# A change to a kernel

A Trainium2 kernel in raw Bass. Each change is traced through the code before it is run; then its result is given, and at the end why.

## The inputs

The reference program's inputs, by name, type and shape:

~~~text
x: float32 [32, 128, 128]
ctx_1024: float32 [32, 128, 128]
L0_attn_Wq: float32 [128, 1024]
L0_attn_Wk: float32 [128, 1024]
L0_attn_Wv: float32 [128, 1024]
L0_attn_Wo: float32 [1024, 128]
L0_attn_betas: float32 [1, 16, 1, 64]
L0_xattn_Wq: float32 [128, 128]
L0_xattn_Wk: float32 [128, 128]
L0_xattn_Wv: float32 [128, 128]
L0_ffn_Wg: float32 [128, 8]
L0_ffn_bg: float32 [8]
L0_ffn_W1: float32 [8, 128, 512]
L0_ffn_b1: float32 [8, 512]
L0_ffn_W2: float32 [8, 512, 128]
L0_ffn_b2: float32 [8, 128]
~~~

## The kernel

This version passes the check below. Parts that the changes do not touch are left out, as marked.

~~~python
from contextlib import ExitStack
import numpy as np
import concourse.bass as bass
from concourse import mybir
F32 = mybir.dt.float32
U32 = mybir.dt.uint32
ALU = mybir.AluOpType
ACT = mybir.ActivationFunctionType
X = mybir.AxisListType.X
P = 128
B = 32
D = 128
H = 16
SEG = 2
L = 64
DK = 64
C = 16
J = L // H
HF = C * DK
BANK = 512
EPS = 1e-5
SM_SCALE = 1.0 / np.sqrt(DK)
E = 8
HID = 512
FT = HID // P
G = 4
NG = B // G
def shape_constants():
    ident = np.eye(P, dtype=np.float32)
    tok = np.arange(P)
    head, seg = (tok % L) // J, tok // L
    same = head[:, None] == head[None, :]
    both = same.astype(np.float32)
    first = (same & (seg[:, None] == 0)).astype(np.float32)
    half = D // 2
    scale_vec = (np.arange(0, D, 2, dtype=np.float32) + np.float32(0.4 * D)) / np.float32(1.4 * D)
    pos = np.arange(P, dtype=np.float32)
    scale = scale_vec[None, :] ** (pos / np.float32(512.0))[:, None]
    freqs = np.float32(1.0) / np.float32(10000.0) ** (np.arange(half, dtype=np.float32) / np.float32(half))
    ang = pos[:, None] * freqs[None, :]
    sin, cos = np.sin(ang), np.cos(ang)
    tabs = []
    for s in (scale, np.float32(1.0) / scale):
        for t in (cos, sin):
            tabs.append(np.repeat(t * s, 2, axis=-1).T)
    diff = pos[None, :] - pos[:, None]
    decay = np.where(diff >= 0, np.float32(0.96875) ** np.maximum(diff, 0), 0.0)
    iota = np.tile(np.arange(E, dtype=np.float32), (P, 1))
    eye_sel = np.zeros((P, E * P), np.float32)
    for e in range(E):
        eye_sel[e, e * P:(e + 1) * P] = 1.0
    cols = [ident, both, first] + tabs + [decay, iota, eye_sel]
    return np.ascontiguousarray(np.concatenate(cols, axis=1).astype(np.float32))
CONST_AT = {}
_at = 0
for _n, _w in (("ident", P), ("both", P), ("first", P), ("qcos", P), ("qsin", P), ("kcos", P), ("ksin", P),
               ("decay", P), ("iota", E), ("eye_sel", E * P)):
    CONST_AT[_n] = (_at, _at + _w)
    _at += _w
NCONST = _at
def run_steps(eng, step, n):
    step(0, 0, True, False)
    step(0, 1, True, True)
    with eng.Fori(1, n // 2) as i:
        step(i, 0, True, True)
        step(i, 1, True, True)
    step(n // 2, 0, False, True)
def is_step(t, *values):
    return isinstance(t, int) and t in values
def norm_act(act, n, ready, sq_ready):
    act.wait_ge(ready, 3)
    act.activation(n["dev"][:, :], n["var"][:, :], ACT.Sqrt).then_inc(sq_ready, 1)
def norm_dve(dve, stats, n, ready, sq_ready):
    mean, var, rstd, tmp = (n[k][:, :] for k in ("mean", "var", "rstd", "tmp"))
# ... lines 75 to 96 left out
def attention_phase(nc, consts, const, r_all, stats, x, Wq, Wk, Wv, Wo, betas, scratch_qv, scratch_v):
    with ExitStack() as ctx:
        def sb(name, shape):
            return ctx.enter_context(nc.sbuf_tensor(name, shape, F32))
        def sem(name):
            return ctx.enter_context(nc.semaphore(name))
        def cst(name):
            return const[:, CONST_AT[name][0]:CONST_AT[name][1]]
        w_k, w_q, w_v = sb("w_k", [P, HF]), sb("w_q", [P, HF]), sb("w_v", [P, HF])
        w_o = sb("w_o", [DK, C, D])
        xT = sb("xT", [P, B + 1, P])
        x_cur = [sb(f"x_cur{i}", [P, P]) for i in range(2)]
# ... lines 109 to 131 left out
        banks = [ctx.enter_context(nc.psum_tensor(f"bank{i}", [P, BANK], F32)) for i in range(8)]
        proj_bank, turn_bank, score_bank, mix_bank = banks[0:2], banks[2:4], banks[4:6], banks[6:8]
        loaded = sem("loaded")
# ... lines 135 to 137 left out
        x_pad, x_staged = sem("x_pad"), sem("x_staged")
# ... lines 139 to 146 left out
        turned, qT_evac, kT_evac = sem("turned"), sem("qT_evac"), sem("kT_evac")
# ... lines 148 to 152 left out
        att_ready, att_evac = sem("att_ready"), sem("att_evac")
        out_ready, res_ready = sem("out_ready"), sem("res_ready")
        NLOAD = 6
        block = ctx.enter_context(nc.Block())
# ... lines 157 to 351 left out
        def _(act):
# ... lines 353 to 357 left out
            def step(half, p, one, two):
# ... lines 359 to 391 left out
                if two:
                    q = 1 - p
                    for f in range(4):
                        act.wait_ge(mem_ready, 4 * u + f + 1)
                        if f == 0 and not (isinstance(t, int) and t <= 2):
                            act.wait_ge(att_ready, 4 * (u - 1))
# ... lines 398 to 499 left out
def retention_phase(nc, const, r_all, stats, ctx_in, Wq, Wk, Wv):
    with ExitStack() as ctx:
        def sb(name, shape):
            return ctx.enter_context(nc.sbuf_tensor(name, shape, F32))
        def sem(name):
            return ctx.enter_context(nc.semaphore(name))
        def cst(name):
            return const[:, CONST_AT[name][0]:CONST_AT[name][1]]
# ... lines 508 to 511 left out
        norm = {n: sb("r_" + n, [P, B]) for n in ("mean", "var", "dev", "rstd", "tmp")}
# ... lines 513 to 520 left out
        names = ("x1t", "cxt", "q", "qr", "k", "kr", "score", "out")
        bank = {n: ctx.enter_context(nc.psum_tensor(f"r_{n}", [P, BANK], F32)) for n in names}
        w_loaded, rot_ready = sem("w_loaded"), sem("rot_ready")
        dev_in, dev_out = sem("dev_in"), sem("dev_out")
# ... lines 525 to 530 left out
        out_done, r_ready, bn_done, stats_done = sem("out_done"), sem("r_ready"), sem("bn_done"), sem("stats_done")
        block = ctx.enter_context(nc.Block())
        @block.sync
        def _(sp):
            sp.dma_start(wq[:, :], Wq).then_inc(w_loaded, 16)
            sp.dma_start(wk[:, :], Wk).then_inc(w_loaded, 16)
            sp.dma_start(wv[:, :], Wv).then_inc(w_loaded, 16)
            def step(half, p, one, two):
                t = 2 * half + p
                if one:
                    if not is_step(t, 0, 1):
                        sp.wait_ge(cx_turned, t - 1)
                    sp.dma_start(cx[p][:, :, :], ctx_in[bass.ds(G * t, G)].rearrange("b p d -> p b d")).then_inc(cx_loaded[p], 16)
            run_steps(sp, step, NG)
        @block.gpsimd
        def _(pool):
            def step(half, p, one, two):
                t = 2 * half + p
                if one:
                    pool.wait_ge(scaled, 4 * t + 2)
                    if not is_step(t, 0, 1):
                        pool.wait_ge(scored, t - 1)
                    pool.tensor_tensor(qh[p][:, :, :], q_cos[:, :, :], q_sin[:, :, :], ALU.add).then_inc(qh_ready, 1)
                    pool.wait_ge(scaled, 4 * t + 4)
                    pool.tensor_tensor(kh[p][:, :, :], k_cos[:, :, :], k_sin[:, :, :], ALU.add).then_inc(kh_ready, 1)
            run_steps(pool, step, NG)
# ... lines 557 to 609 left out
        def _(act):
            norm_act(act, norm, dev_in, dev_out)
            def step(half, p, one, two):
                t = 2 * half + p
                if one:
                    act.wait_ge(cx_turned, t + 1)
                    if not is_step(t, 0):
                        act.wait_ge(v_done, t)
                    act.activation(cxT[:, :, :], bank["cxt"][:, :].rearrange("p (g t) -> p g t", g=G), ACT.Copy).then_inc(cxT_evac, 1)
                    act.wait_ge(x1_turned, t + 1)
                    act.activation(x1T[:, :, :], bank["x1t"][:, :].rearrange("p (g t) -> p g t", g=G), ACT.Copy).then_inc(x1T_evac, 1)
                    act.wait_ge(v_done, t + 1)
                    if not is_step(t, 0, 1):
                        act.wait_ge(out_done, t - 1)
                    act.activation(vh[p][:, :, :], bank["x1t"][:, :].rearrange("p (g t) -> p g t", g=G), ACT.Copy).then_inc(v_evac, 1)
            run_steps(act, step, NG)
# ... lines 626 to 673 left out
def gate_phase(nc, const, r_all, stats, x2T, pick_w, Wg, bg):
    with ExitStack() as ctx:
        def sb(name, shape):
            return ctx.enter_context(nc.sbuf_tensor(name, shape, F32))
        def sem(name):
            return ctx.enter_context(nc.semaphore(name))
        def cst(name):
            return const[:, CONST_AT[name][0]:CONST_AT[name][1]]
        wg, bg_rep = sb("wg", [P, E]), sb("bg_rep", [P, E])
        norm = {n: sb("g_" + n, [P, B]) for n in ("mean", "var", "dev", "rstd", "tmp")}
        x2 = [sb(f"x2_{i}", [P, G, D]) for i in range(2)]
        x2T_cur = [sb(f"x2T_{i}", [P, G, P]) for i in range(2)]
        logits, ex, hot = (sb(n, [P, B, E]) for n in ("logits", "ex", "hot"))
        top, total, inv, index = (sb(n, [P, B]) for n in ("top", "total", "inv", "index"))
        turn = [ctx.enter_context(nc.psum_tensor(f"g_turn{i}", [P, BANK], F32)) for i in range(2)]
        logit_bank = [ctx.enter_context(nc.psum_tensor(f"g_logit{i}", [P, BANK], F32)) for i in range(2)]
        w_loaded, dev_in, dev_out = sem("g_w_loaded"), sem("g_dev_in"), sem("g_dev_out")
        x2_ready, x2_turned, x2T_evac, x2_kept = sem("x2_ready"), sem("x2_turned"), sem("x2T_evac"), sem("x2_kept")
        gated, logit_ready = sem("gated"), sem("logit_ready")
        done, exp_done = sem("gate_done"), sem("gate_exp")
        block = ctx.enter_context(nc.Block())
        @block.sync
        def _(sp):
            sp.dma_start(wg[:, :], Wg).then_inc(w_loaded, 16)
            sp.dma_start(bg_rep[:, :], bg.rearrange("(o e) -> o e", o=1).to_broadcast([P, E])).then_inc(w_loaded, 16)
        @block.tensor
        def _(pe):
            pe.wait_ge(w_loaded, 32)
            def step(half, p, one, two):
                t = 2 * half + p
                u = t - 1
                q = 1 - p
                if one:
                    pe.wait_ge(x2_ready, t + 1)
                    if not is_step(t, 0, 1):
                        pe.wait_ge(x2T_evac, t - 1)
                    for i in range(G):
                        last = pe.transpose(turn[p][:, i * P:(i + 1) * P], x2[p][:, i, :], cst("ident"))
                    last.then_inc(x2_turned, 1)
                if two:
                    pe.wait_ge(x2T_evac, u + 1)
                    if not is_step(t, 1, 2):
                        pe.wait_ge(logit_ready, u - 1)
                    for i in range(G):
                        last = pe.matmul(logit_bank[q][:, i * E:(i + 1) * E], x2T_cur[q][:, i, :], wg[:, :], start=True, stop=True)
                    last.then_inc(gated, 1)
            run_steps(pe, step, NG)
        @block.scalar
        def _(act):
            norm_act(act, norm, dev_in, dev_out)
            def step(half, p, one, two):
                t = 2 * half + p
                if one:
                    act.wait_ge(x2_turned, t + 1)
                    if not is_step(t, 0, 1):
                        act.wait_ge(gated, t - 1)
                        act.wait_ge(x2_kept, 2 * (t - 1))
                    act.activation(x2T_cur[p][:, :, :], turn[p][:, :].rearrange("p (g t) -> p g t", g=G), ACT.Copy).then_inc(x2T_evac, 1)
            run_steps(act, step, NG)
            act.wait_ge(done, 2)
            act.activation(ex[:, :, :], logits[:, :, :], ACT.Exp).then_inc(exp_done, 1)
        @block.gpsimd
        def _(pool):
            def step(half, p, one, two):
                t = 2 * half + p
                if one:
                    pool.wait_ge(x2_ready, t + 1)
                    pool.tensor_copy(r_all[:, bass.ds(G * t, G), :], x2[p][:, :, :]).then_inc(x2_kept, 1)
                    pool.wait_ge(x2T_evac, t + 1)
                    pool.tensor_copy(x2T[:, bass.ds(G * t, G), :], x2T_cur[p][:, :, :]).then_inc(x2_kept, 1)
            run_steps(pool, step, NG)
        @block.vector
        def _(dve):
            norm_dve(dve, stats, norm, dev_in, dev_out)
            dve.wait_ge(w_loaded, 32)
            def step(half, p, one, two):
                t = 2 * half + p
                u = t - 1
                q = 1 - p
                if one:
                    if not is_step(t, 0, 1):
                        dve.wait_ge(x2_turned, t - 1)
                        dve.wait_ge(x2_kept, 2 * (t - 1))
                    for i in range(G):
                        b = G * t + i
                        last = dve.tensor_scalar(x2[p][:, i, :], r_all[:, bass.ds(b, 1), :].rearrange("p o d -> p (o d)"),
                                                 norm["mean"][:, bass.ds(b, 1)], norm["rstd"][:, bass.ds(b, 1)], ALU.subtract, ALU.mult)
                    last.then_inc(x2_ready, 1)
                if two:
                    dve.wait_ge(gated, u + 1)
                    dve.tensor_tensor(logits[:, bass.ds(G * u, G), :], logit_bank[q][:, 0:G * E].rearrange("p (g e) -> p g e", e=E),
                                      bg_rep[:, :].unsqueeze(1).to_broadcast([P, G, E]), ALU.add).then_inc(logit_ready, 1)
            run_steps(dve, step, NG)
            def bc(t):
                return t[:, :].unsqueeze(2).to_broadcast([P, B, E])
# ... lines 769 to 788 left out
            dve.tensor_reduce(index[:, :], hot[:, :, :], X, ALU.min).then_inc(done, 1)
            dve.wait_ge(done, 10)
            dve.tensor_tensor(hot[:, :, :], bc(index), iota, ALU.is_equal).then_inc(done, 1)
            dve.wait_ge(done, 11)
            dve.tensor_tensor(pick_w[:, :, :], hot[:, :, :], bc(top), ALU.mult).then_inc(done, 1)
def dense_phase(nc, x2T, r_all, stats, pick_w, W1, b1, W2, b2, out):
    with ExitStack() as ctx:
        def sb(name, shape):
            return ctx.enter_context(nc.sbuf_tensor(name, shape, F32))
        def sem(name):
            return ctx.enter_context(nc.semaphore(name))
        w1, w2 = sb("w1", [P, E, HID]), sb("w2", [P, E, FT, D])
        b1c, b2r = sb("b1c", [P, E, FT]), sb("b2r", [P, E, D])
        hT = [sb(f"hT{i}", [P, FT, G * P]) for i in range(2)]
        y = sb("y", [P, G, D])
        norm = {n: sb("o_" + n, [P, B]) for n in ("mean", "var", "dev", "rstd", "tmp")}
        o = [sb(f"o_{i}", [P, G, D]) for i in range(2)]
        h_bank = [ctx.enter_context(nc.psum_tensor(f"h_bank{n}", [P, BANK], F32)) for n in range(4)]
        y_bank = [ctx.enter_context(nc.psum_tensor(f"y_bank{n}", [P, BANK], F32)) for n in range(2)]
        loaded, hid, act_done, y_ready, y_added = sem("e_loaded"), sem("hid"), sem("act_done"), sem("y_ready"), sem("y_added")
        y_kept, bn_done, stats_done = sem("y_kept"), sem("e_bn"), sem("e_stats")
        dev_in, dev_out, o_ready = sem("e_dev_in"), sem("e_dev_out"), sem("o_ready")
        stored = [sem(f"stored{i}") for i in range(2)]
        block = ctx.enter_context(nc.Block())
        @block.sync
        def _(sp):
            sp.dma_start(w1[:, :, :], W1.rearrange("e d h -> d e h")).then_inc(loaded, 16)
            sp.dma_start(w2[:, :, :, :], W2.rearrange("e (f p) d -> p e f d", p=P)).then_inc(loaded, 16)
            for e in range(E):
                sp.dma_start(b1c[:, e, :], b1[e:e + 1, :].rearrange("o (f p) -> p (o f)", p=P), allow_slow_non_contiguous=True).then_inc(loaded, 16)
            sp.dma_start(b2r[:, :, :], b2.rearrange("(o e) d -> o e d", o=1).to_broadcast([P, E, D])).then_inc(loaded, 16)
            for g in range(NG):
                sp.wait_ge(o_ready, g + 1)
                sp.dma_start(out[G * g:G * g + G].rearrange("b p d -> p b d"), o[g % 2][:, :, :]).then_inc(stored[g % 2], 16)
            for i in range(2):
                sp.wait_ge(stored[i], 16 * NG // 2)
        @block.tensor
        def _(pe):
            pe.wait_ge(loaded, 16 * (3 + E))
            with pe.Fori(0, NG) as g:
                def second(e):
                    pe.wait_ge(act_done, E * FT * g + FT * (e + 1))
                    if e >= 2:
                        pe.wait_ge(y_added, E * g + e - 1)
                    else:
                        pe.wait_ge(y_added, E * g)
                    for i in range(G):
                        for f in range(FT):
                            last = pe.matmul(y_bank[e % 2][:, i * P:(i + 1) * P], hT[e % 2][:, f, i * P:(i + 1) * P],
                                             w2[:, e, f, :], start=(f == 0), stop=(f == FT - 1))
                    last.then_inc(y_ready, 1)
                for e in range(E):
                    for f in range(FT):
                        pe.wait_ge(act_done, E * FT * g + max(FT * e + f - 3, 0))
                        pe.matmul(h_bank[f][:, :], w1[:, e, f * P:(f + 1) * P],
                                  x2T[:, bass.ds(G * g, G), :].rearrange("p g t -> p (g t)"), start=True, stop=True).then_inc(hid, 1)
                    if e:
                        second(e - 1)
                second(E - 1)
        @block.scalar
        def _(act):
            act.wait_ge(loaded, 16 * (3 + E))
            with act.Fori(0, NG) as g:
                for e in range(E):
                    for f in range(FT):
                        act.wait_ge(hid, E * FT * g + FT * e + f + 1)
                        act.wait_ge(y_ready, E * g + max(e - 1, 0))
                        act.activation(hT[e % 2][:, f, :], h_bank[f][:, :], ACT.Silu, bias=b1c[:, e, f:f + 1]).then_inc(act_done, 1)
            norm_act(act, norm, dev_in, dev_out)
        @block.vector
        def _(dve):
            dve.wait_ge(loaded, 16 * (3 + E))
            with dve.Fori(0, NG) as g:
                for e in range(E):
                    dve.wait_ge(y_ready, E * g + e + 1)
                    for i in range(G):
                        w = pick_w[:, bass.ds(G * g + i, 1), e:e + 1].rearrange("p o c -> p (o c)")
                        xb = r_all[:, bass.ds(G * g + i, 1), :].rearrange("p o d -> p (o d)")
                        last = dve.scalar_tensor_tensor(xb, y_bank[e % 2][:, i * P:(i + 1) * P], w, xb, ALU.mult, ALU.add)
                    last.then_inc(y_added, 1)
                    dve.wait_ge(y_added, E * g + e + 1)
                    for i in range(G):
                        w = pick_w[:, bass.ds(G * g + i, 1), e:e + 1].rearrange("p o c -> p (o c)")
                        xb = r_all[:, bass.ds(G * g + i, 1), :].rearrange("p o d -> p (o d)")
                        last = dve.scalar_tensor_tensor(xb, b2r[:, e, :], w, xb, ALU.mult, ALU.add)
                    last.then_inc(y_kept, 1)
                    dve.wait_ge(y_kept, E * g + e + 1)
                dve.wait_ge(loaded, 16 * (3 + E))
                for i in range(G):
                    last = dve.bn_stats(stats[:, bass.ds(G * g + i, 1), :].rearrange("p o d -> p (o d)"),
                                        r_all[:, bass.ds(G * g + i, 1), :].rearrange("p o d -> p (o d)"))
                last.then_inc(stats_done, 1)
            dve.wait_ge(stats_done, NG)
            norm_dve(dve, stats, norm, dev_in, dev_out)
            for g in range(NG):
                if g >= 2:
                    dve.wait_ge(stored[g % 2], 16 * (g // 2))
                for i in range(G):
                    b = G * g + i
                    last = dve.tensor_scalar(o[g % 2][:, i, :], r_all[:, b, :], norm["mean"][:, b:b + 1], norm["rstd"][:, b:b + 1], ALU.subtract, ALU.mult)
                last.then_inc(o_ready, 1)
def build(nc, x, context, Wq, Wk, Wv, Wo, betas, xWq, xWk, xWv, Wg, bg, W1, b1, W2, b2, consts, out):
    with ExitStack() as ctx:
        const = ctx.enter_context(nc.sbuf_tensor("const", [P, NCONST], F32))
        r_all = ctx.enter_context(nc.sbuf_tensor("r_all", [P, B, D], F32))
        stats = ctx.enter_context(nc.sbuf_tensor("stats", [P, B, 6], F32))
        scratch_qv = nc.dram_tensor("scratch_qv", (B, P, C, 3 * DK), F32, kind="Internal").ap()
        scratch_v = nc.dram_tensor("scratch_v", (B, P, C, DK), F32, kind="Internal").ap()
        attention_phase(nc, consts, const, r_all, stats, x, Wq, Wk, Wv, Wo, betas, scratch_qv, scratch_v)
        retention_phase(nc, const, r_all, stats, context, xWq, xWk, xWv)
        x2T = ctx.enter_context(nc.sbuf_tensor("x2T", [P, B, P], F32))
        pick_w = ctx.enter_context(nc.sbuf_tensor("pick_w", [P, B, E], F32))
        gate_phase(nc, const, r_all, stats, x2T, pick_w, Wg, bg)
        dense_phase(nc, x2T, r_all, stats, pick_w, W1, b1, W2, b2, out)
_NAMES = ["x", "ctx_1024", "L0_attn_Wq", "L0_attn_Wk", "L0_attn_Wv", "L0_attn_Wo", "L0_attn_betas",
          "L0_xattn_Wq", "L0_xattn_Wk", "L0_xattn_Wv", "L0_ffn_Wg", "L0_ffn_bg", "L0_ffn_W1", "L0_ffn_b1",
          "L0_ffn_W2", "L0_ffn_b2"]
def kernel(**inputs):
# ... lines 907 to 912 left out
    for name in _NAMES:
        a = _np.ascontiguousarray(inputs[name])
        arrays[f"in_{name}_dram"] = a
        args.append(nc.dram_tensor(f"in_{name}_dram", a.shape, _mybir.dt.from_np(a.dtype), kind="ExternalInput").ap())
    a = shape_constants()
    arrays["in_consts_dram"] = a
    args.append(nc.dram_tensor("in_consts_dram", a.shape, _mybir.dt.from_np(a.dtype), kind="ExternalInput").ap())
    args.append(nc.dram_tensor("out_0_dram", (B, P, D), F32, kind="ExternalOutput").ap())
# ... lines 921 to 924 left out
~~~

## The check

Each version is built for the chip and then run in the instruction-level simulator with its race detector on. The run must end, and the outputs must be finite and agree with the reference within bounds. A version can fail by a data race, a semaphore race, a deadlock, NaN or inf, wrong values, a read of memory that it has not written, or a refusal by the build. The simulator fills memory that was never written with NaN and refuses most reads of bytes that still belong to an earlier tile.

## Change 1, to the kernel above

~~~diff
--- before.py
+++ after.py
@@ -25,6 +25,7 @@
 FT = HID // P
 G = 4
 NG = B // G
+NT = B + E - 1
 def shape_constants():
     ident = np.eye(P, dtype=np.float32)
     tok = np.arange(P)
@@ -45,26 +46,34 @@
             tabs.append(np.repeat(t * s, 2, axis=-1).T)
     diff = pos[None, :] - pos[:, None]
     decay = np.where(diff >= 0, np.float32(0.96875) ** np.maximum(diff, 0), 0.0)
-    iota = np.tile(np.arange(E, dtype=np.float32), (P, 1))
-    eye_sel = np.zeros((P, E * P), np.float32)
-    for e in range(E):
-        eye_sel[e, e * P:(e + 1) * P] = 1.0
-    cols = [ident, both, first] + tabs + [decay, iota, eye_sel]
+    def row(values):
+        return np.tile(np.asarray(values, np.float32).reshape(1, -1), (P, 1))
+    iota = row(np.arange(E))
+    below = (tok[:, None] < tok[None, :]).astype(np.float32)
+    ones = np.ones((P, P), np.float32)
+    upto = row(np.arange(E)[None, :] <= np.arange(E)[:, None])
+    tile_at = row(np.arange(NT))
+    full = row(P * np.arange(B))
+    cols = [ident, both, first] + tabs + [decay, iota, below, ones, upto, tile_at, full]
     return np.ascontiguousarray(np.concatenate(cols, axis=1).astype(np.float32))
 CONST_AT = {}
 _at = 0
 for _n, _w in (("ident", P), ("both", P), ("first", P), ("qcos", P), ("qsin", P), ("kcos", P), ("ksin", P),
-               ("decay", P), ("iota", E), ("eye_sel", E * P)):
+               ("decay", P), ("iota", E), ("below", P), ("ones", P), ("upto", E * E),
+               ("tile_at", NT), ("full", B)):
     CONST_AT[_n] = (_at, _at + _w)
     _at += _w
 NCONST = _at
-def run_steps(eng, step, n):
-    step(0, 0, True, False)
-    step(0, 1, True, True)
-    with eng.Fori(1, n // 2) as i:
+def run_steps(eng, step, n, peeled=1):
+    for i in range(peeled):
+        step(i, 0, True, i > 0)
+        step(i, 1, True, True)
+    with eng.Fori(peeled, n // 2) as i:
         step(i, 0, True, True)
         step(i, 1, True, True)
-    step(n // 2, 0, False, True)
+    if n % 2:
+        step(n // 2, 0, True, True)
+    step(n // 2, n % 2, False, True)
 def is_step(t, *values):
     return isinstance(t, int) and t in values
 def norm_act(act, n, ready, sq_ready):
@@ -393,8 +402,6 @@
                     q = 1 - p
                     for f in range(4):
                         act.wait_ge(mem_ready, 4 * u + f + 1)
-                        if f == 0 and not (isinstance(t, int) and t <= 2):
-                            act.wait_ge(att_ready, 4 * (u - 1))
                         act.activation(lhs[q][DK:, :, 4 * f:4 * f + 4, :],
                                        mix_bank[f % 2][DK:, :].rearrange("p (n h k) -> p n h k", n=SEG, h=4), ACT.Copy).then_inc(mem_evac, 1)
                 if one:
@@ -497,7 +504,7 @@
                     dve.wait_ge(sq_summed, t + 1)
                     dve.reciprocal(sq_rec[:, :], sq_sum[:, :]).then_inc(sq_inv, 1)
             run_steps(dve, step, B)
-def retention_phase(nc, const, r_all, stats, ctx_in, Wq, Wk, Wv):
+def retention_phase(nc, const, r_all, stats, ctx_in, Wq, Wk, Wv, preload):
     with ExitStack() as ctx:
         def sb(name, shape):
             return ctx.enter_context(nc.sbuf_tensor(name, shape, F32))
@@ -518,9 +525,11 @@
         kh = [sb(f"kh{i}", [P, G, P]) for i in range(2)]
         vh = [sb(f"vh{i}", [P, G, D]) for i in range(2)]
         sc = sb("sc", [P, G, P])
+        zero = sb("zero", [P, D])
         names = ("x1t", "cxt", "q", "qr", "k", "kr", "score", "out")
         bank = {n: ctx.enter_context(nc.psum_tensor(f"r_{n}", [P, BANK], F32)) for n in names}
         w_loaded, rot_ready = sem("w_loaded"), sem("rot_ready")
+        zeroed, preloaded = sem("zeroed"), sem("preloaded")
         dev_in, dev_out = sem("dev_in"), sem("dev_out")
         cx_loaded = [sem(f"cx_loaded{i}") for i in range(2)]
         x1_ready, x1_turned, x1T_evac = sem("x1_ready"), sem("x1_turned"), sem("x1T_evac")
@@ -542,8 +551,15 @@
                         sp.wait_ge(cx_turned, t - 1)
                     sp.dma_start(cx[p][:, :, :], ctx_in[bass.ds(G * t, G)].rearrange("b p d -> p b d")).then_inc(cx_loaded[p], 16)
             run_steps(sp, step, NG)
+            sp.wait_ge(zeroed, 1)
+            for target, source in preload:
+                if source is None:
+                    source = zero[:, :].unsqueeze(1).to_broadcast([P, NT, D])
+                sp.dma_start(target, source).then_inc(preloaded, 16)
+            sp.wait_ge(preloaded, 16 * len(preload))
         @block.gpsimd
         def _(pool):
+            pool.memset(zero[:, :], 0.0).then_inc(zeroed, 1)
             def step(half, p, one, two):
                 t = 2 * half + p
                 if one:
@@ -671,7 +687,7 @@
                         dve.bn_stats(stats[:, bass.ds(G * u + i, 1), :].rearrange("p o d -> p (o d)"),
                                      r_all[:, bass.ds(G * u + i, 1), :].rearrange("p o d -> p (o d)"))
             run_steps(dve, step, NG)
-def gate_phase(nc, const, r_all, stats, x2T, pick_w, Wg, bg):
+def gate_phase(nc, const, r_all, stats, top, place, tile_expert, w1b, Wg, bg, b1, sorted_x):
     with ExitStack() as ctx:
         def sb(name, shape):
             return ctx.enter_context(nc.sbuf_tensor(name, shape, F32))
@@ -682,23 +698,35 @@
         wg, bg_rep = sb("wg", [P, E]), sb("bg_rep", [P, E])
         norm = {n: sb("g_" + n, [P, B]) for n in ("mean", "var", "dev", "rstd", "tmp")}
         x2 = [sb(f"x2_{i}", [P, G, D]) for i in range(2)]
-        x2T_cur = [sb(f"x2T_{i}", [P, G, P]) for i in range(2)]
+        x2T = [sb(f"x2T_{i}", [P, G, P]) for i in range(2)]
         logits, ex, hot = (sb(n, [P, B, E]) for n in ("logits", "ex", "hot"))
-        top, total, inv, index = (sb(n, [P, B]) for n in ("top", "total", "inv", "index"))
+        total, inv, index = (sb(n, [P, B]) for n in ("total", "inv", "index"))
+        b1_rows = sb("b1_rows", [E * FT, P])
+        count, upto_batch = sb("count", [P, B, E]), [sb(f"upto_batch{i}", [P, B, E]) for i in range(2)]
+        is_full, tiles, by_expert = sb("is_full", [P, E, B]), sb("tiles", [P, E]), sb("by_expert", [P, E, E])
+        tile_end, tile_start = sb("tile_end", [P, E]), sb("tile_start", [P, E])
+        after, expert_f = sb("after", [P, NT, E - 1]), sb("expert_f", [P, NT])
+        row_of, place_f = sb("row_of", [P, B, E]), sb("place_f", [P, B])
+        b1_bank = ctx.enter_context(nc.psum_tensor("b1_bank", [P, BANK], F32))
+        rank_bank = ctx.enter_context(nc.psum_tensor("rank_bank", [P, 2, B, E], F32))
         turn = [ctx.enter_context(nc.psum_tensor(f"g_turn{i}", [P, BANK], F32)) for i in range(2)]
         logit_bank = [ctx.enter_context(nc.psum_tensor(f"g_logit{i}", [P, BANK], F32)) for i in range(2)]
         w_loaded, dev_in, dev_out = sem("g_w_loaded"), sem("g_dev_in"), sem("g_dev_out")
         x2_ready, x2_turned, x2T_evac, x2_kept = sem("x2_ready"), sem("x2_turned"), sem("x2T_evac"), sem("x2_kept")
         gated, logit_ready = sem("gated"), sem("logit_ready")
         done, exp_done = sem("gate_done"), sem("gate_exp")
+        b1_turned, b1_kept = sem("b1_turned"), sem("b1_kept")
+        hot_ready, ranked, placed, scattered = sem("hot_ready"), sem("ranked"), sem("placed"), sem("scattered")
         block = ctx.enter_context(nc.Block())
         @block.sync
         def _(sp):
             sp.dma_start(wg[:, :], Wg).then_inc(w_loaded, 16)
             sp.dma_start(bg_rep[:, :], bg.rearrange("(o e) -> o e", o=1).to_broadcast([P, E])).then_inc(w_loaded, 16)
+            sp.dma_start(b1_rows[:, :], b1.rearrange("e (f p) -> (e f) p", p=P)).then_inc(w_loaded, 16)
         @block.tensor
         def _(pe):
-            pe.wait_ge(w_loaded, 32)
+            pe.wait_ge(w_loaded, 48)
+            pe.transpose(b1_bank[:, 0:E * FT], b1_rows[:, :], cst("ident")[0:E * FT, 0:E * FT]).then_inc(b1_turned, 1)
             def step(half, p, one, two):
                 t = 2 * half + p
                 u = t - 1
@@ -712,12 +740,14 @@
                     last.then_inc(x2_turned, 1)
                 if two:
                     pe.wait_ge(x2T_evac, u + 1)
-                    if not is_step(t, 1, 2):
-                        pe.wait_ge(logit_ready, u - 1)
                     for i in range(G):
-                        last = pe.matmul(logit_bank[q][:, i * E:(i + 1) * E], x2T_cur[q][:, i, :], wg[:, :], start=True, stop=True)
+                        last = pe.matmul(logit_bank[q][:, i * E:(i + 1) * E], x2T[q][:, i, :], wg[:, :], start=True, stop=True)
                     last.then_inc(gated, 1)
             run_steps(pe, step, NG)
+            pe.wait_ge(hot_ready, 1)
+            flat = hot[:, :, :].rearrange("p b e -> p (b e)")
+            pe.matmul(rank_bank[:, 0, :, :].rearrange("p b e -> p (b e)"), cst("below"), flat, start=True, stop=True)
+            pe.matmul(rank_bank[:, 1, :, :].rearrange("p b e -> p (b e)"), cst("ones"), flat, start=True, stop=True).then_inc(ranked, 1)
         @block.scalar
         def _(act):
             norm_act(act, norm, dev_in, dev_out)
@@ -727,8 +757,7 @@
                     act.wait_ge(x2_turned, t + 1)
                     if not is_step(t, 0, 1):
                         act.wait_ge(gated, t - 1)
-                        act.wait_ge(x2_kept, 2 * (t - 1))
-                    act.activation(x2T_cur[p][:, :, :], turn[p][:, :].rearrange("p (g t) -> p g t", g=G), ACT.Copy).then_inc(x2T_evac, 1)
+                    act.activation(x2T[p][:, :, :], turn[p][:, :].rearrange("p (g t) -> p g t", g=G), ACT.Copy).then_inc(x2T_evac, 1)
             run_steps(act, step, NG)
             act.wait_ge(done, 2)
             act.activation(ex[:, :, :], logits[:, :, :], ACT.Exp).then_inc(exp_done, 1)
@@ -739,13 +768,19 @@
                 if one:
                     pool.wait_ge(x2_ready, t + 1)
                     pool.tensor_copy(r_all[:, bass.ds(G * t, G), :], x2[p][:, :, :]).then_inc(x2_kept, 1)
-                    pool.wait_ge(x2T_evac, t + 1)
-                    pool.tensor_copy(x2T[:, bass.ds(G * t, G), :], x2T_cur[p][:, :, :]).then_inc(x2_kept, 1)
             run_steps(pool, step, NG)
+            pool.wait_ge(x2_kept, NG)
+            pool.wait_ge(placed, 1)
+            for b in range(B):
+                pool.indirect_dma_start(sorted_x, bass.IndirectOffsetOnAxis(ap=place[:, b:b + 1], axis=0),
+                                        r_all[:, b, :], None).then_inc(scattered, 16)
+            pool.wait_ge(scattered, 16 * B)
         @block.vector
         def _(dve):
             norm_dve(dve, stats, norm, dev_in, dev_out)
-            dve.wait_ge(w_loaded, 32)
+            dve.wait_ge(w_loaded, 48)
+            dve.wait_ge(b1_turned, 1)
+            dve.tensor_copy(w1b[:, :, HID:], b1_bank[:, 0:E * FT].rearrange("p (e f) -> p e f", f=FT)).then_inc(b1_kept, 1)
             def step(half, p, one, two):
                 t = 2 * half + p
                 u = t - 1
@@ -753,7 +788,7 @@
                 if one:
                     if not is_step(t, 0, 1):
                         dve.wait_ge(x2_turned, t - 1)
-                        dve.wait_ge(x2_kept, 2 * (t - 1))
+                        dve.wait_ge(x2_kept, t - 1)
                     for i in range(G):
                         b = G * t + i
                         last = dve.tensor_scalar(x2[p][:, i, :], r_all[:, bass.ds(b, 1), :].rearrange("p o d -> p (o d)"),
@@ -788,95 +823,214 @@
             dve.wait_ge(done, 9)
             dve.tensor_reduce(index[:, :], hot[:, :, :], X, ALU.min).then_inc(done, 1)
             dve.wait_ge(done, 10)
-            dve.tensor_tensor(hot[:, :, :], bc(index), iota, ALU.is_equal).then_inc(done, 1)
-            dve.wait_ge(done, 11)
-            dve.tensor_tensor(pick_w[:, :, :], hot[:, :, :], bc(top), ALU.mult).then_inc(done, 1)
-def dense_phase(nc, x2T, r_all, stats, pick_w, W1, b1, W2, b2, out):
+            dve.tensor_tensor(hot[:, :, :], bc(index), iota, ALU.is_equal).then_inc(hot_ready, 1)
+            dve.wait_ge(ranked, 1)
+            dve.tensor_copy(count[:, :, :], rank_bank[:, 1, :, :])
+            dve.tensor_copy(upto_batch[0][:, :, :], rank_bank[:, 1, :, :]).then_inc(done, 1)
+            n, shift, cur = 11, 1, 0
+            while shift < B:
+                a, z = upto_batch[cur], upto_batch[1 - cur]
+                dve.wait_ge(done, n)
+                dve.tensor_copy(z[:, 0:shift, :], a[:, 0:shift, :])
+                dve.tensor_tensor(z[:, shift:, :], a[:, shift:, :], a[:, 0:B - shift, :], ALU.add).then_inc(done, 1)
+                n, shift, cur = n + 1, 2 * shift, 1 - cur
+            upto, spare = upto_batch[cur], upto_batch[1 - cur]
+            dve.wait_ge(done, n)
+            dve.tensor_tensor(is_full[:, :, :], upto[:, B - 1, :].unsqueeze(2).to_broadcast([P, E, B]),
+                              cst("full").unsqueeze(1).to_broadcast([P, E, B]), ALU.is_gt).then_inc(done, 1)
+            dve.tensor_tensor(spare[:, :, :], upto[:, :, :], count[:, :, :], ALU.subtract).then_inc(done, 1)
+            dve.wait_ge(done, n + 1)
+            dve.tensor_reduce(tiles[:, :], is_full[:, :, :], X, ALU.add).then_inc(done, 1)
+            dve.wait_ge(done, n + 2)
+            dve.tensor_tensor(row_of[:, :, :], spare[:, :, :], rank_bank[:, 0, :, :], ALU.add).then_inc(done, 1)
+            dve.wait_ge(done, n + 3)
+            dve.tensor_tensor(by_expert[:, :, :], tiles[:, :].unsqueeze(1).to_broadcast([P, E, E]),
+                              cst("upto").rearrange("p (e f) -> p e f", f=E), ALU.mult).then_inc(done, 1)
+            dve.wait_ge(done, n + 5)
+            dve.tensor_reduce(tile_end[:, :], by_expert[:, :, :], X, ALU.add).then_inc(done, 1)
+            dve.wait_ge(done, n + 6)
+            dve.tensor_tensor(tile_start[:, :], tile_end[:, :], tiles[:, :], ALU.subtract).then_inc(done, 1)
+            dve.tensor_tensor(after[:, :, :], cst("tile_at").unsqueeze(2).to_broadcast([P, NT, E - 1]),
+                              tile_end[:, 0:E - 1].unsqueeze(1).to_broadcast([P, NT, E - 1]), ALU.is_ge).then_inc(done, 1)
+            dve.wait_ge(done, n + 7)
+            dve.scalar_tensor_tensor(row_of[:, :, :], tile_start[:, :].unsqueeze(1).to_broadcast([P, B, E]), float(P),
+                                     row_of[:, :, :], ALU.mult, ALU.add).then_inc(done, 1)
+            dve.wait_ge(done, n + 8)
+            dve.tensor_reduce(expert_f[:, :], after[:, :, :], X, ALU.add).then_inc(done, 1)
+            dve.wait_ge(done, n + 9)
+            dve.tensor_tensor(row_of[:, :, :], row_of[:, :, :], hot[:, :, :], ALU.mult).then_inc(done, 1)
+            dve.wait_ge(done, n + 11)
+            dve.tensor_reduce(place_f[:, :], row_of[:, :, :], X, ALU.add).then_inc(done, 1)
+            dve.tensor_copy(tile_expert[:, :], expert_f[:, :])
+            dve.wait_ge(done, n + 12)
+            dve.tensor_copy(place[:, :], place_f[:, :]).then_inc(placed, 1)
+def expert_phase(nc, const, w1b, w2, b2r, tile_expert, sorted_x, sorted_y):
     with ExitStack() as ctx:
         def sb(name, shape):
             return ctx.enter_context(nc.sbuf_tensor(name, shape, F32))
         def sem(name):
             return ctx.enter_context(nc.semaphore(name))
-        w1, w2 = sb("w1", [P, E, HID]), sb("w2", [P, E, FT, D])
-        b1c, b2r = sb("b1c", [P, E, FT]), sb("b2r", [P, E, D])
-        hT = [sb(f"hT{i}", [P, FT, G * P]) for i in range(2)]
-        y = sb("y", [P, G, D])
+        def two(name, shape):
+            return [sb(f"{name}{i}", shape) for i in range(2)]
+        def banks(name):
+            return [ctx.enter_context(nc.psum_tensor(f"{name}{i}", [P, BANK], F32)) for i in range(2)]
+        ident = const[:, CONST_AT["ident"][0]:CONST_AT["ident"][1]]
+        xs = sb("xs", [P, NT + 1, D])
+        x_cur, xT, w1_cur = two("e_x", [P, D]), two("e_xT", [P, P]), two("w1_cur", [P, HID + FT])
+        hT, y = two("hT", [P, FT, P]), two("y", [P, D])
+        turn_bank, y_bank = banks("e_turn"), banks("y_bank")
+        h_bank = [banks("h_bank_a"), banks("h_bank_b")]
+        cuts = (0, 3, 12, 24, NT)
+        x_loaded = [sem(f"xs_loaded{i}") for i in range(len(cuts) - 1)]
+        pad_done, x_staged, turned, xT_evac = sem("pad_done"), sem("e_x_staged"), sem("e_turned"), sem("e_xT_evac")
+        w1_staged, hid, hid_done = sem("w1_staged"), sem("hid"), sem("hid_done")
+        y_done, y_added = sem("y_done"), sem("y_added")
+        stored = [sem(f"y_stored{i}") for i in range(2)]
+        block = ctx.enter_context(nc.Block())
+        def expert_of(eng, t):
+            return eng.value_load(tile_expert[0:1, bass.ds(t, 1)], min_val=0, max_val=E - 1)
+        @block.sync
+        def _(sp):
+            rows = sorted_x.rearrange("(t p) d -> p t d", p=P)
+            for i, ready in enumerate(x_loaded):
+                a, z = cuts[i], cuts[i + 1]
+                sp.dma_start(xs[:, a:z, :], rows[:, a:z, :]).then_inc(ready, 16)
+            out_rows = sorted_y.rearrange("(t p) d -> p t d", p=P)
+            def step(half, p, one, two):
+                if two:
+                    u, q = 2 * half + p - 1, 1 - p
+                    sp.wait_ge(y_added, u + 1)
+                    sp.dma_start(out_rows[:, bass.ds(u, 1), :].rearrange("p o d -> p (o d)"), y[q][:, :]).then_inc(stored[q], 16)
+            run_steps(sp, step, NT)
+            sp.wait_ge(stored[0], 16 * ((NT + 1) // 2))
+            sp.wait_ge(stored[1], 16 * (NT // 2))
+        @block.gpsimd
+        def _(pool):
+            def stage(t, p):
+                if not is_step(t, 0, 1):
+                    pool.wait_ge(turned, t - 1)
+                pool.tensor_copy(x_cur[p][:, :], xs[:, bass.ds(t, 1), :].rearrange("p o d -> p (o d)")).then_inc(x_staged, 1)
+            pool.memset(xs[:, NT:NT + 1, :], 0.0).then_inc(pad_done, 1)
+            pool.wait_ge(pad_done, 1)
+            for ready in x_loaded:
+                pool.wait_ge(ready, 16)
+            stage(0, 0)
+            def step(half, p, one, two):
+                if one:
+                    stage(2 * half + p + 1, 1 - p)
+            run_steps(pool, step, NT)
+        @block.tensor
+        def _(pe):
+            def turn(t, p):
+                pe.wait_ge(x_staged, t + 1)
+                if not is_step(t, 0, 1):
+                    pe.wait_ge(xT_evac, t - 1)
+                pe.transpose(turn_bank[p][:, 0:P], x_cur[p][:, :], ident).then_inc(turned, 1)
+            turn(0, 0)
+            def step(half, p, one, two):
+                t = 2 * half + p
+                u, q = t - 1, 1 - p
+                if one:
+                    pe.wait_ge(w1_staged, t + 1)
+                    pe.wait_ge(xT_evac, t + 1)
+                    if not is_step(t, 0, 1):
+                        pe.wait_ge(hid_done, FT * (t - 1))
+                    for part in range(2):
+                        for f in range(FT // 2 * part, FT // 2 * (part + 1)):
+                            last = pe.matmul(h_bank[p][part][:, f * P:(f + 1) * P], w1_cur[p][:, f * P:(f + 1) * P], xT[p][:, :],
+                                             start=True, stop=True)
+                        last.then_inc(hid, 1)
+                    turn(t + 1, 1 - p)
+                if two:
+                    e = expert_of(pe, u)
+                    pe.wait_ge(hid_done, FT * (u + 1))
+                    if not one:
+                        pe.wait_ge(y_added, u - 1)
+                    for f in range(FT):
+                        last = pe.matmul(y_bank[q][:, 0:D], hT[q][:, f, :],
+                                         w2[:, bass.ds(e, 1), f, :].rearrange("p o d -> p (o d)"),
+                                         start=(f == 0), stop=(f == FT - 1))
+                    last.then_inc(y_done, 1)
+            run_steps(pe, step, NT)
+        @block.scalar
+        def _(act):
+            def step(half, p, one, two):
+                t = 2 * half + p
+                if one:
+                    for f in range(FT):
+                        part = f // (FT // 2)
+                        if f % (FT // 2) == 0:
+                            act.wait_ge(hid, 2 * t + part + 1)
+                        if f == 0 and not is_step(t, 0, 1):
+                            act.wait_ge(y_done, t - 1)
+                        act.activation(hT[p][:, f, :], h_bank[p][part][:, f * P:(f + 1) * P], ACT.Silu,
+                                       bias=w1_cur[p][:, HID + f:HID + f + 1]).then_inc(hid_done, 1)
+            run_steps(act, step, NT)
+        @block.vector
+        def _(dve):
+            def stage(t, p):
+                e = expert_of(dve, t)
+                if not is_step(t, 0, 1):
+                    dve.wait_ge(hid_done, FT * (t - 1))
+                dve.tensor_copy(w1_cur[p][:, :], w1b[:, bass.ds(e, 1), :].rearrange("p o d -> p (o d)")).then_inc(w1_staged, 1)
+            def evac(t, p):
+                dve.wait_ge(turned, t + 1)
+                dve.tensor_copy(xT[p][:, :], turn_bank[p][:, 0:P]).then_inc(xT_evac, 1)
+            stage(0, 0)
+            evac(0, 0)
+            def step(half, p, one, two):
+                t = 2 * half + p
+                u, q = t - 1, 1 - p
+                if one:
+                    if not is_step(t, NT - 1):
+                        stage(t + 1, 1 - p)
+                    evac(t + 1, 1 - p)
+                if two:
+                    e = expert_of(dve, u)
+                    dve.wait_ge(y_done, u + 1)
+                    if not is_step(t, 1, 2):
+                        dve.wait_ge(stored[q], 16 * (half if p == 1 else half - 1))
+                    dve.tensor_tensor(y[q][:, :], y_bank[q][:, 0:D], b2r[:, bass.ds(e, 1), :].rearrange("p o d -> p (o d)"),
+                                      ALU.add).then_inc(y_added, 1)
+            run_steps(dve, step, NT, peeled=2)
+def finish_phase(nc, r_all, stats, top, place, sorted_y, out):
+    with ExitStack() as ctx:
+        def sb(name, shape):
+            return ctx.enter_context(nc.sbuf_tensor(name, shape, F32))
+        def sem(name):
+            return ctx.enter_context(nc.semaphore(name))
+        y_tok = sb("y_tok", [P, B, D])
         norm = {n: sb("o_" + n, [P, B]) for n in ("mean", "var", "dev", "rstd", "tmp")}
         o = [sb(f"o_{i}", [P, G, D]) for i in range(2)]
-        h_bank = [ctx.enter_context(nc.psum_tensor(f"h_bank{n}", [P, BANK], F32)) for n in range(4)]
-        y_bank = [ctx.enter_context(nc.psum_tensor(f"y_bank{n}", [P, BANK], F32)) for n in range(2)]
-        loaded, hid, act_done, y_ready, y_added = sem("e_loaded"), sem("hid"), sem("act_done"), sem("y_ready"), sem("y_added")
-        y_kept, bn_done, stats_done = sem("y_kept"), sem("e_bn"), sem("e_stats")
-        dev_in, dev_out, o_ready = sem("e_dev_in"), sem("e_dev_out"), sem("o_ready")
-        stored = [sem(f"stored{i}") for i in range(2)]
+        gathered = [sem(f"gathered{g}") for g in range(NG)]
+        added, stats_done, dev_in, dev_out, o_ready = sem("f_added"), sem("f_stats"), sem("f_dev_in"), sem("f_dev_out"), sem("o_ready")
+        stored = [sem(f"o_stored{i}") for i in range(2)]
         block = ctx.enter_context(nc.Block())
+        @block.gpsimd
+        def _(pool):
+            for b in range(B):
+                pool.indirect_dma_start(y_tok[:, b, :], None, sorted_y,
+                                        bass.IndirectOffsetOnAxis(ap=place[:, b:b + 1], axis=0)).then_inc(gathered[b // G], 16)
         @block.sync
         def _(sp):
-            sp.dma_start(w1[:, :, :], W1.rearrange("e d h -> d e h")).then_inc(loaded, 16)
-            sp.dma_start(w2[:, :, :, :], W2.rearrange("e (f p) d -> p e f d", p=P)).then_inc(loaded, 16)
-            for e in range(E):
-                sp.dma_start(b1c[:, e, :], b1[e:e + 1, :].rearrange("o (f p) -> p (o f)", p=P), allow_slow_non_contiguous=True).then_inc(loaded, 16)
-            sp.dma_start(b2r[:, :, :], b2.rearrange("(o e) d -> o e d", o=1).to_broadcast([P, E, D])).then_inc(loaded, 16)
             for g in range(NG):
                 sp.wait_ge(o_ready, g + 1)
                 sp.dma_start(out[G * g:G * g + G].rearrange("b p d -> p b d"), o[g % 2][:, :, :]).then_inc(stored[g % 2], 16)
             for i in range(2):
                 sp.wait_ge(stored[i], 16 * NG // 2)
-        @block.tensor
-        def _(pe):
-            pe.wait_ge(loaded, 16 * (3 + E))
-            with pe.Fori(0, NG) as g:
-                def second(e):
-                    pe.wait_ge(act_done, E * FT * g + FT * (e + 1))
-                    if e >= 2:
-                        pe.wait_ge(y_added, E * g + e - 1)
-                    else:
-                        pe.wait_ge(y_added, E * g)
-                    for i in range(G):
-                        for f in range(FT):
-                            last = pe.matmul(y_bank[e % 2][:, i * P:(i + 1) * P], hT[e % 2][:, f, i * P:(i + 1) * P],
-                                             w2[:, e, f, :], start=(f == 0), stop=(f == FT - 1))
-                    last.then_inc(y_ready, 1)
-                for e in range(E):
-                    for f in range(FT):
-                        pe.wait_ge(act_done, E * FT * g + max(FT * e + f - 3, 0))
-                        pe.matmul(h_bank[f][:, :], w1[:, e, f * P:(f + 1) * P],
-                                  x2T[:, bass.ds(G * g, G), :].rearrange("p g t -> p (g t)"), start=True, stop=True).then_inc(hid, 1)
-                    if e:
-                        second(e - 1)
-                second(E - 1)
         @block.scalar
         def _(act):
-            act.wait_ge(loaded, 16 * (3 + E))
-            with act.Fori(0, NG) as g:
-                for e in range(E):
-                    for f in range(FT):
-                        act.wait_ge(hid, E * FT * g + FT * e + f + 1)
-                        act.wait_ge(y_ready, E * g + max(e - 1, 0))
-                        act.activation(hT[e % 2][:, f, :], h_bank[f][:, :], ACT.Silu, bias=b1c[:, e, f:f + 1]).then_inc(act_done, 1)
             norm_act(act, norm, dev_in, dev_out)
         @block.vector
         def _(dve):
-            dve.wait_ge(loaded, 16 * (3 + E))
-            with dve.Fori(0, NG) as g:
-                for e in range(E):
-                    dve.wait_ge(y_ready, E * g + e + 1)
-                    for i in range(G):
-                        w = pick_w[:, bass.ds(G * g + i, 1), e:e + 1].rearrange("p o c -> p (o c)")
-                        xb = r_all[:, bass.ds(G * g + i, 1), :].rearrange("p o d -> p (o d)")
-                        last = dve.scalar_tensor_tensor(xb, y_bank[e % 2][:, i * P:(i + 1) * P], w, xb, ALU.mult, ALU.add)
-                    last.then_inc(y_added, 1)
-                    dve.wait_ge(y_added, E * g + e + 1)
-                    for i in range(G):
-                        w = pick_w[:, bass.ds(G * g + i, 1), e:e + 1].rearrange("p o c -> p (o c)")
-                        xb = r_all[:, bass.ds(G * g + i, 1), :].rearrange("p o d -> p (o d)")
-                        last = dve.scalar_tensor_tensor(xb, b2r[:, e, :], w, xb, ALU.mult, ALU.add)
-                    last.then_inc(y_kept, 1)
-                    dve.wait_ge(y_kept, E * g + e + 1)
-                dve.wait_ge(loaded, 16 * (3 + E))
-                for i in range(G):
-                    last = dve.bn_stats(stats[:, bass.ds(G * g + i, 1), :].rearrange("p o d -> p (o d)"),
-                                        r_all[:, bass.ds(G * g + i, 1), :].rearrange("p o d -> p (o d)"))
+            for g in range(NG):
+                dve.wait_ge(gathered[g], 16 * G)
+                for b in range(G * g, G * g + G):
+                    last = dve.scalar_tensor_tensor(r_all[:, b, :], y_tok[:, b, :], top[:, b:b + 1], r_all[:, b, :], ALU.mult, ALU.add)
+                last.then_inc(added, 1)
+                dve.wait_ge(added, g + 1)
+                for b in range(G * g, G * g + G):
+                    last = dve.bn_stats(stats[:, b, :], r_all[:, b, :])
                 last.then_inc(stats_done, 1)
             dve.wait_ge(stats_done, NG)
             norm_dve(dve, stats, norm, dev_in, dev_out)
@@ -885,7 +1039,8 @@
                     dve.wait_ge(stored[g % 2], 16 * (g // 2))
                 for i in range(G):
                     b = G * g + i
-                    last = dve.tensor_scalar(o[g % 2][:, i, :], r_all[:, b, :], norm["mean"][:, b:b + 1], norm["rstd"][:, b:b + 1], ALU.subtract, ALU.mult)
+                    last = dve.tensor_scalar(o[g % 2][:, i, :], r_all[:, b, :], norm["mean"][:, b:b + 1], norm["rstd"][:, b:b + 1],
+                                             ALU.subtract, ALU.mult)
                 last.then_inc(o_ready, 1)
 def build(nc, x, context, Wq, Wk, Wv, Wo, betas, xWq, xWk, xWv, Wg, bg, W1, b1, W2, b2, consts, out):
     with ExitStack() as ctx:
@@ -894,12 +1049,23 @@
         stats = ctx.enter_context(nc.sbuf_tensor("stats", [P, B, 6], F32))
         scratch_qv = nc.dram_tensor("scratch_qv", (B, P, C, 3 * DK), F32, kind="Internal").ap()
         scratch_v = nc.dram_tensor("scratch_v", (B, P, C, DK), F32, kind="Internal").ap()
+        sorted_x = nc.dram_tensor("sorted_x", (NT * P, D), F32, kind="Internal").ap()
+        sorted_y = nc.dram_tensor("sorted_y", (NT * P, D), F32, kind="Internal").ap()
         attention_phase(nc, consts, const, r_all, stats, x, Wq, Wk, Wv, Wo, betas, scratch_qv, scratch_v)
-        retention_phase(nc, const, r_all, stats, context, xWq, xWk, xWv)
-        x2T = ctx.enter_context(nc.sbuf_tensor("x2T", [P, B, P], F32))
-        pick_w = ctx.enter_context(nc.sbuf_tensor("pick_w", [P, B, E], F32))
-        gate_phase(nc, const, r_all, stats, x2T, pick_w, Wg, bg)
-        dense_phase(nc, x2T, r_all, stats, pick_w, W1, b1, W2, b2, out)
+        w1b = ctx.enter_context(nc.sbuf_tensor("w1b", [P, E, HID + FT], F32))
+        w2 = ctx.enter_context(nc.sbuf_tensor("w2", [P, E, FT, D], F32))
+        b2r = ctx.enter_context(nc.sbuf_tensor("b2r", [P, E, D], F32))
+        top = ctx.enter_context(nc.sbuf_tensor("top", [P, B], F32))
+        place = ctx.enter_context(nc.sbuf_tensor("place", [P, B], U32))
+        tile_expert = ctx.enter_context(nc.sbuf_tensor("tile_expert", [P, NT], U32))
+        preload = ((sorted_x.rearrange("(t p) d -> p t d", p=P), None),
+                   (w1b[:, :, 0:HID], W1.rearrange("e d h -> d e h")),
+                   (w2[:, :, :, :], W2.rearrange("e (f p) d -> p e f d", p=P)),
+                   (b2r[:, :, :], b2.rearrange("(o e) d -> o e d", o=1).to_broadcast([P, E, D])))
+        retention_phase(nc, const, r_all, stats, context, xWq, xWk, xWv, preload)
+        gate_phase(nc, const, r_all, stats, top, place, tile_expert, w1b, Wg, bg, b1, sorted_x)
+        expert_phase(nc, const, w1b, w2, b2r, tile_expert, sorted_x, sorted_y)
+        finish_phase(nc, r_all, stats, top, place, sorted_y, out)
 _NAMES = ["x", "ctx_1024", "L0_attn_Wq", "L0_attn_Wk", "L0_attn_Wv", "L0_attn_Wo", "L0_attn_betas",
           "L0_xattn_Wq", "L0_xattn_Wk", "L0_xattn_Wv", "L0_ffn_Wg", "L0_ffn_bg", "L0_ffn_W1", "L0_ffn_b1",
           "L0_ffn_W2", "L0_ffn_b2"]
~~~

### Trace

1. The diff in order.
 - Constants: `NT = B + E - 1` = 39; `eye_sel` goes; `below`, `ones`, `upto`, `tile_at`, `full` come.
 - `run_steps` gains `peeled` and an odd-n tail.
 - Attention ACT loses its `att_ready` wait before writing `lhs[q][DK:]`.
 - Retention gains `zero`, `zeroed`, `preloaded` and four DMAs on SP.
 - Gate gains a `b1` transpose, `rank_bank`, a placement computation on DVE, and a scatter; PE loses the `logit_ready` wait, ACT loses its `x2_kept` wait, and Pool loses one copy.
 - `expert_phase` and `finish_phase` replace `dense_phase`; `build` allocates the shared tensors.

2. `run_steps`. With n = 8 and peeled = 1 the calls are t = 0, 1, the loop 2..7, then `step(4, 0, False, True)`, as before. With n = 39: t = 0, 1, loop i = 1..18 gives 2..37, `step(19, 0, True, True)` is t = 38, and `step(19, 1, False, True)` is t = 39 with u = 38. With peeled = 2, t = 0..3 are Python integers. Each tile is visited once.

3. Attention. Can ACT overwrite `lhs[q][DK:]` while PE still reads tile u-2? The remaining wait is `mem_ready, 4 * u + f + 1`. If PE issues tile u-2's att matmuls before tile u's mem matmuls, that wait implies them, since the Trainium skill's TensorE page states that matmuls start and complete in program order. The PE body is left out, so this stays a residual risk.

4. Retention preload. SP waits `zeroed` 1, raised by Pool's memset of `zero`, then issues four DMAs and waits 64 = 16·4. Targets are disjoint: `sorted_x`, `w1b[:, :, 0:HID]`, `w2`, `b2r`. The zero fill covers all 39·128 rows, so padding rows are defined before any load. Added SBUF is about 16.1 + 16 + 4 KiB plus small tensors; `const` shrinks from 2056 to 1423 columns. That is small against roughly 208 KiB.

5. Gate, `logit_bank[q]`. Does anything keep PE's write for u behind DVE's read of u-2? PE waits `x2T_evac, u + 1`, which needs `x2_turned`, which needs `x2_ready` u+1. DVE raises that in step u, after step u-1 has issued logits u-2 on the same in-order queue. For u = 2: the third `x2_ready` follows logits 0. Closed through that chain.

6. Gate, other removed waits. ACT writes `x2T[p]` after `gated, t - 1`, the last remaining reader of tile t-2. Pool now increments `x2_kept` once per tile, so DVE's `x2_kept, t - 1` means tile t-2 is copied, and `x2_kept, NG` before the scatter covers all eight. The counts agree.

7. `b1`. `b1_rows` [32, 128] transposes with a 32×32 identity into `b1_bank[:, 0:32]`; column e·4+f lands in `w1b[:, e, HID+f]`. PE and DVE both wait `w_loaded` 48 for three DMAs. Gate banks: 1 + 1 + 2 + 2 = 6; `rank_bank` is 2·32·8 = 512 floats, exactly one bank. The second `start=True` clears bits and not data, and neither group accumulates, so half 0 survives.

8. Placement counts. `done` is 10 at the index reduce; the copy to `upto_batch[0]` makes 11. Shifts 1, 2, 4, 8, 16 make 16, with n = 16 and cur = 1. Then `is_full` 17, `spare` 18, `tiles` 19 (waits 17), `row_of` 20 (waits 18), `by_expert` 21 (waits 19), `tile_end` 22 (waits 21), `tile_start` 23 and `after` 24 (wait 22), scaled `row_of` 25 (waits 23, covering 20), `expert_f` 26 (waits 24), `row_of * hot` 27 (waits 25), `place_f` 28 (waits 27), `place` (waits 28). `tile_expert` reads `expert_f` after 27, which covers 26. Each wait covers its producer. `row_of` takes one PSUM input only, which is legal.

9. Placement values. `is_full[e, b]` is count > 128·b, so its sum is the ceiling of count/128. `upto` gives inclusive tile ends; the total is at most 32 + 7 = 39. `after` over seven ends gives experts 0..7. `below` gives the rank within a batch, `spare` the earlier batches. Places are unique and inside 4992 rows, so no scatter index repeats.

10. Scatter and gather. The 32 indirect DMAs share `scattered`, but only the full 512 is waited on, so no partial count is trusted. Their actual rows are disjoint. The gather uses `gathered[b // G]`, waited at 64 = 4·16. Both are issued on Pool, the engine the skill's DMA page names for indirect DMA.

11. Expert, staging. Pool stages 0..39; tile 39 reads the memset column `xs[:, NT]`, closed by `pad_done`. PE turns 0..39, and DVE evacuates 0..39. `x_cur[p]` is rewritten after `turned, t - 1`, meaning tile t-2. DVE's `evac(t + 1)` overwrites the xT of tile t-1; it waits for turn t+1, issued on PE after the hidden matmuls of t-1 and t.

12. Expert, hidden path. `h_bank[p]` waits `hid_done` 4(t-1), tile t-2. ACT waits `hid` 2t+part+1, and each half has its own bank, so PE and ACT do not share one. Banks: 2 + 2 + 4 = 8, which fits. `w1_cur` for t+1 waits 4t, so PE's and ACT's uses of tile t-1 are over. `hT[p]` waits `y_done` t-1.

13. Expert, `y_bank[q]`. With `one` true no `y_added` wait exists. In step t = u+1 PE has waited `w1_staged, u + 2`; DVE staged tile u+1 in its step u, after step u-1 added y of u-2. Closed. At t = 39 the `one` part is absent, and `y_added, 37` covers tile 36.

14. Expert, stores. Before rewriting y, p = 1 needs u/2 = half stores on q = 0, and p = 0 needs half-1 on q = 1. At t = 3: stored[0] 16. At t = 4: stored[1] 16. At t = 39: 19·16 for evens 0..36. The final waits of 20 and 19 match even and odd tiles.

15. Deadlock. DVE step t waits `hid_done` 4t, which needs ACT tile t-1, needing PE's h(t-1) from step t-1 and y of t-3 from step t-2. Then turn t+1 comes in PE step t after h(t), whose inputs DVE supplied in step t-1. PE's y(t-1) needs only `hid_done` 4t. No cycle appears, and at t = 38 `stage(39)` is skipped because t is an integer there.

16. Finish. `r_all + top·(y + b2)` equals the old sum of the two weighted terms. `added` separates the update from `bn_stats`, and `stats_done` reaches 8.

17. Weighing. Every count printed closes. The riskiest new access is the `y_bank` rewrite without its own wait, closed by `pe.wait_ge(w1_staged, t + 1)`. What remains open is the attention wait, whose PE order is left out, and how the detector treats unordered scatters. The forecast is a pass.

Verdict before the run: it passes the check (chance of passing: 77 in 100).

### Result

The version passed the check.

## Why change 1 passed

A near version failed with a data race:

~~~text
PsumBankConflict: PSUM bank conflict (core 0): PE WRITE(y_bank0) and the earlier DVE READ(y_bank0) both use PSUM bank 2, partitions 0-31, and nothing orders them: the earlier instruction is DVE instruction #1103 and engine PE is only synchronized with DVE instructions through #1102.
Prior Instruction I-3687 : DVE TensorTensor out=[dt.float32@y0_set:[[128, 128], [1, 128]]] in=[dt.float32@y_bank0_set:[[512, 128], [1, 128]], dt.float32@b2r_set:R[DVE_tmp_3692][[1024, 128], [1, 128]]] op=AluOpType.add  update:S[y_added]++1
[cut]
~~~

From that version to this one:

~~~diff
--- before.py
+++ after.py
@@ -945,4 +945,6 @@
                     e = expert_of(pe, u)
                     pe.wait_ge(hid_done, FT * (u + 1))
+                    if not one:
+                        pe.wait_ge(y_added, u - 1)
                     for f in range(FT):
                         last = pe.matmul(y_bank[q][:, 0:D], hT[q][:, f, :],
~~~

The place most easily broken is the last rewrite of `y_bank[0]`. PE may write tile u's output into `y_bank[q]` only after DVE has added tile u-2 out of it. While `one` is true, `pe.wait_ge(w1_staged, t + 1)` orders this: with t = u + 1, DVE stages tile u+1 in its step u, after step u-1 issued the add of y(u-2).

At t = 39, `one` is False and u = 38, q = 0. PE's newest DVE waits are then from step 38: `w1_staged` 39 and `xT_evac` 39, both raised in DVE step 37 before that step's add of y(36). `if not one:` / `pe.wait_ge(y_added, u - 1)` waits for 37, which covers tile 36.

The near version differs by these two lines only. Its message names PE's write of `y_bank0` against DVE's earlier TensorTensor read, #1103, with PE synchronized through #1102. That fits `evac(38)` directly before the add of y(36); the tile number is likely, since the message does not print it. The rule, that same-bank accesses by two engines need an order, is in the message and on the skill's PSUM page. The simulator pass does not settle the chip's behaviour.

The trace in hindsight. The forecast was right. Step 13 decided it: it traced the implied order through `w1_staged, u + 2` and then saw that at t = 39 "the `one` part is absent, and `y_added, 37` covers tile 36", which is the line the near version lacks.

One step has a false word. Step 15: "PE's y(t-1) needs only `hid_done` 4t"; at t = 39, y(38) also waits `y_added` 37. No cycle follows: beyond waits already met, DVE's step 37 needs there only `y_done` 37, which PE raises in its step 37, and `stored[0]` 288, the stores of even tiles through 34, which SP issues after the add in DVE's step 35.

Step 17 named the rewrite closed by `w1_staged`, the steady trips; the last trip was closed in step 13.

Step 3 rested on the left-out attention PE body; the pass settles that doubt, and the scatter doubt of step 17, for the simulator.

To carry over. When a buffer's reuse is ordered only through another semaphore waited in the `one` part of a pipelined step, check the drain trip where that part is absent: find the last wait actually made and whether it comes before or after the read it must cover.
